# Tenth one-hot table lookup, deeper mark buffering and a PE warm-up step before the first tile's last transpose group

A Trainium2 kernel in raw Bass, reviewed for correctness before it was run.

## The reference

~~~python
import numpy as np
import jax
import jax.numpy as jnp
def _softmax(x, axis=-1):
    return jax.nn.softmax(x, axis=axis)
def _gelu(x):
    return jax.nn.gelu(x, approximate=True)
def _silu(x):
    return jax.nn.silu(x)
def _sigmoid(x):
    return jax.nn.sigmoid(x)
def _layernorm(x, axis=-1, eps=1e-05):
    m = jnp.mean(x, axis=axis, keepdims=True)
    v = jnp.var(x, axis=axis, keepdims=True)
    return (x - m) / jnp.sqrt(v + eps)
def _scatter_add(tgt, idx, src, axis=0):
    return tgt.at[idx].add(src)
def _segment_sum(src, seg, n):
    return jax.ops.segment_sum(src, seg, n)
kernel_name = 'mk_dlrm_tower_d1_rec_r8_637d7f'
def setup_inputs(seed: int=0):
    np.random.seed(seed)
    _w = jnp.asarray
    def _rec_inputs():
        import jax
        import jax.numpy as jnp
        _tk = jax.random.key(seed)
        dense_ctx = jax.random.normal(jax.random.fold_in(_tk, 190), (512, 16), jnp.float32)
        ids = jnp.stack([jax.random.randint(jax.random.fold_in(_tk, 200 + f), (512,), 0, v, jnp.int32) for f, v in enumerate([1250, 1000, 1000, 1250, 12500, 12500, 1250, 125000, 1000, 12500, 1250, 1250, 1000, 1250, 12500, 1000, 12500, 1000, 1000, 1250, 1250, 12500, 1000, 1000, 1250, 1000, 12500])], axis=1)
        tbl_0 = 0.05 * jax.random.normal(jax.random.fold_in(_tk, 500 + 0), (1250, 128), jnp.float32)
        tbl_1 = 0.05 * jax.random.normal(jax.random.fold_in(_tk, 500 + 1), (1000, 128), jnp.float32)
        tbl_2 = 0.05 * jax.random.normal(jax.random.fold_in(_tk, 500 + 2), (1000, 128), jnp.float32)
        tbl_3 = 0.05 * jax.random.normal(jax.random.fold_in(_tk, 500 + 3), (1250, 128), jnp.float32)
        tbl_4 = 0.05 * jax.random.normal(jax.random.fold_in(_tk, 500 + 4), (12500, 128), jnp.float32)
        tbl_5 = 0.05 * jax.random.normal(jax.random.fold_in(_tk, 500 + 5), (12500, 128), jnp.float32)
        tbl_6 = 0.05 * jax.random.normal(jax.random.fold_in(_tk, 500 + 6), (1250, 128), jnp.float32)
        tbl_7 = 0.05 * jax.random.normal(jax.random.fold_in(_tk, 500 + 7), (125000, 128), jnp.float32)
        tbl_8 = 0.05 * jax.random.normal(jax.random.fold_in(_tk, 500 + 8), (1000, 128), jnp.float32)
        tbl_9 = 0.05 * jax.random.normal(jax.random.fold_in(_tk, 500 + 9), (12500, 128), jnp.float32)
        tbl_10 = 0.05 * jax.random.normal(jax.random.fold_in(_tk, 500 + 10), (1250, 128), jnp.float32)
        tbl_11 = 0.05 * jax.random.normal(jax.random.fold_in(_tk, 500 + 11), (1250, 128), jnp.float32)
        tbl_12 = 0.05 * jax.random.normal(jax.random.fold_in(_tk, 500 + 12), (1000, 128), jnp.float32)
        tbl_13 = 0.05 * jax.random.normal(jax.random.fold_in(_tk, 500 + 13), (1250, 128), jnp.float32)
        tbl_14 = 0.05 * jax.random.normal(jax.random.fold_in(_tk, 500 + 14), (12500, 128), jnp.float32)
        tbl_15 = 0.05 * jax.random.normal(jax.random.fold_in(_tk, 500 + 15), (1000, 128), jnp.float32)
        tbl_16 = 0.05 * jax.random.normal(jax.random.fold_in(_tk, 500 + 16), (12500, 128), jnp.float32)
        tbl_17 = 0.05 * jax.random.normal(jax.random.fold_in(_tk, 500 + 17), (1000, 128), jnp.float32)
        tbl_18 = 0.05 * jax.random.normal(jax.random.fold_in(_tk, 500 + 18), (1000, 128), jnp.float32)
        tbl_19 = 0.05 * jax.random.normal(jax.random.fold_in(_tk, 500 + 19), (1250, 128), jnp.float32)
        tbl_20 = 0.05 * jax.random.normal(jax.random.fold_in(_tk, 500 + 20), (1250, 128), jnp.float32)
        tbl_21 = 0.05 * jax.random.normal(jax.random.fold_in(_tk, 500 + 21), (12500, 128), jnp.float32)
        tbl_22 = 0.05 * jax.random.normal(jax.random.fold_in(_tk, 500 + 22), (1000, 128), jnp.float32)
        tbl_23 = 0.05 * jax.random.normal(jax.random.fold_in(_tk, 500 + 23), (1000, 128), jnp.float32)
        tbl_24 = 0.05 * jax.random.normal(jax.random.fold_in(_tk, 500 + 24), (1250, 128), jnp.float32)
        tbl_25 = 0.05 * jax.random.normal(jax.random.fold_in(_tk, 500 + 25), (1000, 128), jnp.float32)
        tbl_26 = 0.05 * jax.random.normal(jax.random.fold_in(_tk, 500 + 26), (12500, 128), jnp.float32)
        _rk = jax.random.fold_in(_tk, 7)
        W_top1 = 0.0521996 * jax.random.normal(jax.random.fold_in(_tk, 801), (367, 512), jnp.float32)
        W_top2 = 0.0441942 * jax.random.normal(jax.random.fold_in(_tk, 802), (512, 256), jnp.float32)
        W_top3 = 0.0625 * jax.random.normal(jax.random.fold_in(_tk, 803), (256, 1), jnp.float32)
        b_top1 = jnp.zeros((512,), jnp.float32)
        b_top2 = jnp.zeros((256,), jnp.float32)
        return (dense_ctx, ids, tbl_0, tbl_1, tbl_2, tbl_3, tbl_4, tbl_5, tbl_6, tbl_7, tbl_8, tbl_9, tbl_10, tbl_11, tbl_12, tbl_13, tbl_14, tbl_15, tbl_16, tbl_17, tbl_18, tbl_19, tbl_20, tbl_21, tbl_22, tbl_23, tbl_24, tbl_25, tbl_26, W_top1, b_top1, W_top2, b_top2, W_top3)
    dense_ctx, ids, tbl_0, tbl_1, tbl_2, tbl_3, tbl_4, tbl_5, tbl_6, tbl_7, tbl_8, tbl_9, tbl_10, tbl_11, tbl_12, tbl_13, tbl_14, tbl_15, tbl_16, tbl_17, tbl_18, tbl_19, tbl_20, tbl_21, tbl_22, tbl_23, tbl_24, tbl_25, tbl_26, W_top1, b_top1, W_top2, b_top2, W_top3 = _rec_inputs()
    def _L0_rec_setup():
        import jax, jax.numpy as jnp
        import numpy as np
        key = jax.random.key(seed)
        B, F, D = (2048, 27, 128)
        inputs = jax.random.normal(key, (B, F, D), dtype=jnp.float32)
        return {'inputs': inputs, 'num_feas': F}
    _L0_rec_all = _L0_rec_setup()
    _L0_rec_in = {k: v for k, v in _L0_rec_all.items() if k in ()}
    del _L0_rec_all
    return {'dense_ctx': dense_ctx, 'ids': ids, 'tbl_0': tbl_0, 'tbl_1': tbl_1, 'tbl_2': tbl_2, 'tbl_3': tbl_3, 'tbl_4': tbl_4, 'tbl_5': tbl_5, 'tbl_6': tbl_6, 'tbl_7': tbl_7, 'tbl_8': tbl_8, 'tbl_9': tbl_9, 'tbl_10': tbl_10, 'tbl_11': tbl_11, 'tbl_12': tbl_12, 'tbl_13': tbl_13, 'tbl_14': tbl_14, 'tbl_15': tbl_15, 'tbl_16': tbl_16, 'tbl_17': tbl_17, 'tbl_18': tbl_18, 'tbl_19': tbl_19, 'tbl_20': tbl_20, 'tbl_21': tbl_21, 'tbl_22': tbl_22, 'tbl_23': tbl_23, 'tbl_24': tbl_24, 'tbl_25': tbl_25, 'tbl_26': tbl_26, 'W_top1': W_top1, 'b_top1': b_top1, 'W_top2': W_top2, 'b_top2': b_top2, 'W_top3': W_top3}
def reference(dense_ctx, ids, tbl_0, tbl_1, tbl_2, tbl_3, tbl_4, tbl_5, tbl_6, tbl_7, tbl_8, tbl_9, tbl_10, tbl_11, tbl_12, tbl_13, tbl_14, tbl_15, tbl_16, tbl_17, tbl_18, tbl_19, tbl_20, tbl_21, tbl_22, tbl_23, tbl_24, tbl_25, tbl_26, W_top1, b_top1, W_top2, b_top2, W_top3):
    import jax
    import jax.numpy as jnp
    def _L0_rec_ref(inputs, num_feas):
        import jax, jax.numpy as jnp
        import numpy as np
        dot_products = jnp.einsum('bnd,bmd->bnm', inputs, inputs)
        r, c = np.tril_indices(num_feas, k=-1)
        flat_interactions = dot_products[:, c, r]
        return flat_interactions
    e = jnp.stack([tbl_0[ids[:, 0]], tbl_1[ids[:, 1]], tbl_2[ids[:, 2]], tbl_3[ids[:, 3]], tbl_4[ids[:, 4]], tbl_5[ids[:, 5]], tbl_6[ids[:, 6]], tbl_7[ids[:, 7]], tbl_8[ids[:, 8]], tbl_9[ids[:, 9]], tbl_10[ids[:, 10]], tbl_11[ids[:, 11]], tbl_12[ids[:, 12]], tbl_13[ids[:, 13]], tbl_14[ids[:, 14]], tbl_15[ids[:, 15]], tbl_16[ids[:, 16]], tbl_17[ids[:, 17]], tbl_18[ids[:, 18]], tbl_19[ids[:, 19]], tbl_20[ids[:, 20]], tbl_21[ids[:, 21]], tbl_22[ids[:, 22]], tbl_23[ids[:, 23]], tbl_24[ids[:, 24]], tbl_25[ids[:, 25]], tbl_26[ids[:, 26]]], axis=1)
    z = _L0_rec_ref(e, 27)
    z = z.reshape(z.shape[0], -1)
    h = jnp.concatenate([z, dense_ctx], axis=1)
    h = jnp.maximum(h @ W_top1 + b_top1, 0.0)
    h = jnp.maximum(h @ W_top2 + b_top2, 0.0)
    y = h @ W_top3
    return y
_drawn_inputs = setup_inputs
def setup_inputs(seed=0):
    import zlib
    import numpy as np
    out = dict(_drawn_inputs(seed))
    spreads = {'b_top1': (0.0, 0.1), 'b_top2': (0.0, 0.1)}
    factors = {}
    for name, (base, spread) in spreads.items():
        noise = np.random.default_rng([zlib.crc32(name.encode()), seed]).standard_normal(out[name].shape)
        drawn = base * np.exp(spread * noise) if base else spread * noise
        out[name] = jnp.asarray(drawn.astype(out[name].dtype))
    for name, factor in factors.items():
        out[name] = (out[name] * factor).astype(out[name].dtype)
    return out
~~~

## The kernel before

This version passed the check below.

~~~python
from contextlib import ExitStack
import concourse.bass as bass
from concourse import mybir
F32 = mybir.dt.float32
F32R = mybir.dt.float32r
I32 = mybir.dt.int32
ALU = mybir.AluOpType
ACT = mybir.ActivationFunctionType
B, F, D = 512, 27, 128
DENSE, H1, H2 = 16, 512, 256
P = 128
STRIP = 32
BANK = 512
M1, M2 = H1 // P, H2 // P
TILES = [(b, P) for b in range(0, B, P)]
ROWS, ROWS_EACH = 1000, 8
TP = ROWS // ROWS_EACH
TP_EVEN = TP // 16 * 16
FOUND = [(1, 0), (2, 0), (8, 0), (12, 0), (15, 128), (17, 128), (18, 128), (22, 128), (23, 256)]
JOBS = [(s0, B - s0) for _, s0 in FOUND]
NEEDED = [len([1 for s0, _ in JOBS if s0 <= b0]) for b0, _ in TILES]
MARK_SIZE = 1024
def chunks(n):
    return 1 << (MARK_SIZE // n).bit_length() - 1
UNITS = [(j, c, c + chunks(n)) for j, (_, n) in enumerate(JOBS) for c in range(0, ROWS_EACH, chunks(n))]
HELPED = 3
BY_ACT = [u for u in UNITS if u[0] < HELPED and u[2] == ROWS_EACH]
BY_DVE = [u for u in UNITS if u not in BY_ACT]
MARK_BUFS, RAW_BUFS, SPLIT_BUFS, ROW_BUFS = 5, 3, 3, 2
def units_of(j):
    return [u for u in UNITS if u[0] == j]
def through(units, j):
    return len([u for u in units if u[0] <= j])
PLACES = [f for f in range(F) if f not in [x for x, _ in FOUND]] + [f for f, _ in FOUND[::-1]]
def place_of(j):
    return F - 1 - j
N_GATHERED = [F - n for n in NEEDED]
SLOTS = max(N_GATHERED)
AT_ID = [sum(N_GATHERED[:i]) for i in range(len(TILES))]
PER_BANK = BANK // P
GROUPS = [[range(g, min(g + PER_BANK, ng)) for g in range(0, ng, PER_BANK)] for ng in N_GATHERED]
TURN_BANKS = 2
K_STEPS = (F - 1) // 2
PAIRS = F * K_STEPS
BLOCKS = -(-(PAIRS + DENSE) // P)
PAIRS_IN = [min(P, PAIRS - c * P) for c in range(BLOCKS)]
K_IN = [min(P, PAIRS + DENSE - c * P) for c in range(BLOCKS)]
DENSE_AT = PAIRS_IN[-1]
PART_BLOCKS = [[0], list(range(1, BLOCKS))]
EARLY = P // K_STEPS + 1
WARM = 5
WARM_FIRST = 4
WARM_SECOND = 5
def steps():
    turns = [[("turn", i, g) for g in range(len(GROUPS[i]))] for i in range(len(TILES))]
    order = []
    first = NEEDED[0]
    for j in range(first):
        order += [("find", j), turns[0].pop(0)]
    order += turns[0]
    for i in range(len(TILES)):
        t = turns[i + 1] if i + 1 < len(TILES) else []
        lo, hi = NEEDED[i], NEEDED[min(i + 1, len(TILES) - 1)]
        cut = [lo + (hi - lo) * x // 3 for x in range(4)]
        f = [[("find", j) for j in range(cut[x], cut[x + 1])] for x in range(3)]
        l2 = [("l2", i - 1)] if 0 < i < len(TILES) - 1 else []
        l3 = [("l3", i - 1)] if i else []
        if i + 1 < len(TILES):
            order += [("gram", i, 0)] + t[:1] + [("gram", i, 1)] + l2 + f[0] + t[1:2] + l3
        else:
            order += [("gram", i, 0)] + l3 + [("gram", i, 1)]
        if i + 1 == len(TILES):
            order += [("warm", WARM)]
        order += [("pairs", i, 0)] + t[2:3] + [("pairs", i, 1)] + f[1]
        if i + 2 < len(TILES):
            order += t[3:4] + f[2] + t[4:] + [("l1", i)]
        else:
            order += [("l1", i)] + t[3:4] + [("l2", i)] + t[4:]
    order += [("l3", i)]
    return order
STEPS = steps()
RING = [s for s in STEPS if s[0] in ("find", "turn")]
FIRST_RING = len([s for s in STEPS[:STEPS.index(("gram", 0, 0))] if s in RING])
TURNS = [s for s in STEPS if s[0] == "turn"]
def marks_order():
    made, used, before = 0, 0, []
    for s in STEPS:
        n = min(len(UNITS), used + MARK_BUFS)
        before.append(UNITS[made:n])
        made = max(made, n)
        if s[0] == "find":
            used += len(units_of(s[1]))
    return before
def build(nc, ids, found_ids, tables, w1, w2, small, denseT, out):
    ctx = ExitStack()
    with ctx:
        def sb(name, shape, dt=F32):
            return ctx.enter_context(nc.sbuf_tensor(name, shape, dt))
        def pb(name, shape):
            return ctx.enter_context(nc.psum_tensor(name, shape, F32))
        def sem(name):
            return ctx.enter_context(nc.semaphore(name))
        ids_sb = sb("ids_sb", [P, sum(N_GATHERED)], I32)
        rows = sb("rows", [P, ROW_BUFS, SLOTS, D])
        rowsT = sb("rowsT", [P, B * F])
        rowsT_f = rowsT[:, :].rearrange("p (b f) -> p f b", f=F)
        raw = sb("raw", [TP, RAW_BUFS, ROWS_EACH * D])
        high = sb("high", [TP, SPLIT_BUFS, ROWS_EACH * D], F32R)
        low = sb("low", [TP, SPLIT_BUFS, ROWS_EACH * D], F32R)
        fids = sb("fids", [len(FOUND), B], I32)
        fids_r = sb("fids_r", [len(FOUND), B], F32R)
        pick = sb("pick", [len(FOUND), len(FOUND), P], F32R)
        row_no_i = sb("row_no_i", [P, ROWS_EACH], I32)
        row_no = sb("row_no", [P, ROWS_EACH])
        away = sb("away", [TP, MARK_SIZE])
        marks = sb("marks", [TP, MARK_BUFS, MARK_SIZE], F32R)
        gram = sb("gram", [P, F + K_STEPS, STRIP])
        pairs = sb("pairs", [P, F, K_STEPS])
        pairs_flat = pairs[:, :, :].rearrange("p a k -> p (a k)")
        zT = sb("zT", [P, BLOCKS, B])
        w1_sb = sb("w1_sb", [P, BLOCKS, H1])
        w2_sb = sb("w2_sb", [P, M1, H2])
        small_sb = sb("small_sb", [P, M1 + M2 + M2])
        b1_sb, b2_sb, w3_sb = small_sb[:, 0:M1], small_sb[:, M1:M1 + M2], small_sb[:, M1 + M2:]
        h1T = sb("h1T", [P, M1, P])
        h2T = sb("h2T", [P, M2, P])
        y_sb = sb("y_sb", [1, B])
        ident = sb("ident", [P, P])
        turn_ps = pb("turn_ps", [P, TURN_BANKS, BANK])
        ids_ps = pb("ids_ps", [P, 2, BANK])
        gram_ps = pb("gram_ps", [P, STRIP, STRIP])
        chain = pb("chain", [P, 2, BANK])
        ids_in = sem("ids_in")
        fids_in = sem("fids_in")
        raw_in = [sem(f"raw_in{r}") for r in range(RAW_BUFS)]
        w1_in = sem("w1_in")
        w2_in = sem("w2_in")
        small_in = sem("small_in")
        dense_in = sem("dense_in")
        ident_zero = sem("ident_zero")
        ident_ready = sem("ident_ready")
        row_no_made = sem("row_no_made")
        row_no_ready = sem("row_no_ready")
        gram_cleared = sem("gram_cleared")
        pick_ready = sem("pick_ready")
        fids_ready = sem("fids_ready")
        row_in = [[sem(f"row_in{r}_{s}") for s in range(SLOTS)] for r in range(ROW_BUFS)]
        high_ready = sem("high_ready")
        low_ready = sem("low_ready")
        spread = sem("spread")
        marked = sem("marked")
        marked_too = sem("marked_too")
        away_ready = sem("away_ready")
        marks_used = sem("marks_used")
        turned = sem("turned")
        taken = sem("taken")
        products = sem("products")
        regrouped = sem("regrouped")
        repeated = sem("repeated")
        early_ready = sem("early_ready")
        late_ready = sem("late_ready")
        paired = sem("paired")
        z_ready = sem("z_ready")
        l1_done = sem("l1_done")
        h1_ready = sem("h1_ready")
        l2_done = sem("l2_done")
        h2_ready = sem("h2_ready")
        l3_done = sem("l3_done")
        y_ready = sem("y_ready")
        out_done = sem("out_done")
        def ring_bank(step):
            e = RING.index(step)
            if e < FIRST_RING and e % (TURN_BANKS + 2) >= TURN_BANKS:
                at = (e % (TURN_BANKS + 2) - TURN_BANKS) * STRIP // 2
                return gram_ps[:, at:at + STRIP // 2, :].rearrange("p g j -> p (g j)")
            return turn_ps[:, e % (TURN_BANKS + 2 if e < FIRST_RING else TURN_BANKS), :]
        def mark_of(unit, c):
            n = JOBS[unit[0]][1]
            return marks[:, UNITS.index(unit) % MARK_BUFS, (c - unit[1]) * n:(c - unit[1] + 1) * n]
        def marks_of(unit):
            j, c0, c1 = unit
            return marks[:, UNITS.index(unit) % MARK_BUFS, 0:(c1 - c0) * JOBS[j][1]].rearrange(
                "p (c b) -> p c b", c=c1 - c0)
        def window(n, a0, a1):
            flat = gram[0:n, :, :].rearrange("p j i -> p (j i)")
            start = flat[:, (a0 + 1) * STRIP + a0:]
            return bass.AP(start.tensor, start.offset,
                           [list(start.ap[0]), [STRIP + 1, a1 - a0], [STRIP, K_STEPS]])
        block = ctx.enter_context(nc.Block())
        @block.sync
        def _(sp):
            sp.dma_start(ids_sb[:, :], ids).then_inc(ids_in, 16)
            sp.dma_start(fids[:, :], found_ids).then_inc(fids_in, 16)
            for k, (f, _) in enumerate(FOUND):
                if k >= RAW_BUFS:
                    sp.wait_ge(low_ready, k - RAW_BUFS + 1)
                whole = tables[f].rearrange("(p r) d -> p (r d)", r=ROWS_EACH)
                for p0, p1 in ((0, TP_EVEN), (TP_EVEN, TP)):
                    sp.dma_start(raw[p0:p1, k % RAW_BUFS, :], whole[p0:p1, :]).then_inc(raw_in[k % RAW_BUFS], 16)
                if k == 1:
                    sp.dma_start(small_sb[:, :], small).then_inc(small_in, 16)
            sp.dma_start(zT[DENSE_AT:DENSE_AT + DENSE, BLOCKS - 1, :], denseT).then_inc(dense_in, 16)
            for c in range(BLOCKS):
                sp.dma_start(w1_sb[0:K_IN[c], c, :], w1[c * P:c * P + K_IN[c], :]).then_inc(w1_in, 16)
            sp.dma_start(w2_sb[:, :, :], w2.rearrange("(m p) n -> p m n", p=P)).then_inc(w2_in, 16)
            sp.wait_ge(y_ready, len(TILES))
            sp.dma_start(out, y_sb[:, :]).then_inc(out_done, 16)
            sp.wait_ge(out_done, 16)
        @block.gpsimd
        def _(pool):
            nc.gpsimd.memset(ident[:, :], 0.0).then_inc(ident_zero, 1)
            pool.wait_ge(ident_zero, 1)
            nc.gpsimd.affine_select(out=ident[:, :], in_=ident[:, :], compare_op=ALU.not_equal, fill=1.0,
                                    base=0, pattern=[[-1, P]], channel_multiplier=1).then_inc(ident_ready, 1)
            nc.gpsimd.iota(row_no_i[:, :], pattern=[[1, ROWS_EACH]], base=0,
                           channel_multiplier=ROWS_EACH).then_inc(row_no_made, 1)
            for i, (_, n) in enumerate(TILES):
                if i == 0:
                    pool.wait_ge(ids_in, 16)
                for s in range(N_GATHERED[i]):
                    if i >= ROW_BUFS and s % PER_BANK == 0:
                        pool.wait_ge(turned, TURNS.index(("turn", i - ROW_BUFS, s // PER_BANK)) + 1)
                    nc.gpsimd.indirect_dma_start(
                        out=rows[0:n, i % ROW_BUFS, s, :], out_offset=None, in_=tables[PLACES[s]],
                        in_offset=bass.IndirectOffsetOnAxis(ap=ids_sb[0:n, AT_ID[i] + s:AT_ID[i] + s + 1], axis=0),
                    ).then_inc(row_in[i % ROW_BUFS][s], 16)
        @block.tensor
        def _(pe):
            def use_ring(step):
                e = RING.index(step)
                banks = TURN_BANKS + 2 if e < FIRST_RING else TURN_BANKS
                if e >= banks:
                    pe.wait_ge(taken, e - banks + 1)
                return ring_bank(step)
            def spread_ids(j):
                b0, n = JOBS[j]
                if j < HELPED:
                    if j >= 2:
                        pe.wait_ge(away_ready, j - 1)
                    nc.tensor.matmul(chain[:, j % 2, 0:n], pick[:, j, :], fids_r[:, b0:b0 + n],
                                     start=True, stop=True)
                if j >= 2:
                    pe.wait_ge(marked, through(BY_DVE, j - 2))
                nc.tensor.matmul(ids_ps[:, j % 2, 0:n], pick[:, j, :], fids_r[:, b0:b0 + n],
                                 start=True, stop=True).then_inc(spread, 1)
            def warm(times):
                for _ in range(times):
                    nc.tensor.matmul(turn_ps[:, 0, 0:P], ident[:, :], ident[:, :], start=True, stop=True)
            pe.wait_ge(ident_ready, 1)
            warm(WARM_FIRST)
            pe.wait_ge(fids_ready, 1)
            pe.wait_ge(pick_ready, 1)
            spread_ids(0)
            spread_ids(1)
            warm(WARM_SECOND)
            pe.wait_ge(gram_cleared, 1)
            in_ring = 0
            for step in STEPS:
                kind, i = step[:2]
                in_ring += kind in ("find", "turn")
                if kind == "find":
                    _, n = JOBS[i]
                    bank = use_ring(step)
                    pe.wait_ge(low_ready, i + 1)
                    for unit in units_of(i):
                        _, c0, c1 = unit
                        if c1 == ROWS_EACH and i + 2 < len(JOBS):
                            spread_ids(i + 2)
                        if unit in BY_ACT:
                            pe.wait_ge(marked_too, BY_ACT.index(unit) + 1)
                        else:
                            pe.wait_ge(marked, BY_DVE.index(unit) + 1)
                        for c in range(c0, c1):
                            for part in (high, low):
                                last = nc.tensor.matmul(
                                    bank[:, 0:n], part[:, i % SPLIT_BUFS, c * D:(c + 1) * D], mark_of(unit, c),
                                    start=c == 0 and part is high, stop=c == ROWS_EACH - 1 and part is low)
                        last.then_inc(marks_used, 1)
                elif kind == "turn":
                    n = TILES[i][1]
                    bank = use_ring(step)
                    for m, s in enumerate(GROUPS[i][step[2]]):
                        pe.wait_ge(row_in[i % ROW_BUFS][s], 16 * (i // ROW_BUFS + 1))
                        last = nc.tensor.transpose(bank[:, m * n:(m + 1) * n],
                                                   rows[0:n, i % ROW_BUFS, s, :], ident[0:n, 0:n])
                    last.then_inc(turned, 1)
                elif kind == "gram":
                    b0, n = TILES[i]
                    half = step[2]
                    if half == 0:
                        pe.wait_ge(taken, in_ring)
                        if i >= 1:
                            pe.wait_ge(regrouped, i)
                    for g in range(half * STRIP // 2, (half + 1) * STRIP // 2):
                        for s in range(n // STRIP):
                            at = (b0 + s * STRIP + g) * F
                            places = rowsT[:, at:at + F]
                            last = nc.tensor.matmul(gram_ps[s * STRIP:s * STRIP + F, g, 0:F], places, places,
                                                    start=True, stop=True)
                    if half == 1:
                        last.then_inc(products, 1)
                elif kind == "pairs":
                    n = TILES[i][1]
                    if step[2] == 0:
                        pe.wait_ge(early_ready, i + 1)
                        if i >= 1:
                            pe.wait_ge(y_ready, i)
                    else:
                        pe.wait_ge(late_ready, i + 1)
                    for c in PART_BLOCKS[step[2]]:
                        last = nc.tensor.transpose(chain[0:PAIRS_IN[c], step[2], c * P:c * P + n],
                                                   pairs_flat[0:n, c * P:c * P + PAIRS_IN[c]],
                                                   ident[0:n, 0:n])
                    last.then_inc(paired, 1)
                elif kind == "l1":
                    b0, n = TILES[i]
                    if i == 0:
                        pe.wait_ge(w1_in, 16 * BLOCKS)
                        pe.wait_ge(dense_in, 16)
                    for m in range(M1):
                        if m >= 2:
                            pe.wait_ge(h1_ready, M1 * i + m - 1)
                        for c in range(BLOCKS):
                            if m == 0 and c < 2:
                                pe.wait_ge(z_ready, 2 * i + c + 1)
                            last = nc.tensor.matmul(chain[:, m % 2, m * P:m * P + n],
                                                    w1_sb[0:K_IN[c], c, m * P:(m + 1) * P],
                                                    zT[0:K_IN[c], c, b0:b0 + n],
                                                    start=c == 0, stop=c == BLOCKS - 1)
                        last.then_inc(l1_done, 1)
                elif kind == "l2":
                    n = TILES[i][1]
                    if i == 0:
                        pe.wait_ge(w2_in, 16)
                    pe.wait_ge(h1_ready, M1 * i + M1 - 1)
                    for m in range(M2):
                        for c in range(M1):
                            if m == 0 and c == M1 - 1:
                                pe.wait_ge(h1_ready, M1 * i + M1)
                            last = nc.tensor.matmul(chain[:, m % 2, m * P:m * P + n],
                                                    w2_sb[:, c, m * P:(m + 1) * P], h1T[:, c, 0:n],
                                                    start=c == 0, stop=c == M1 - 1)
                        last.then_inc(l2_done, 1)
                elif kind == "warm":
                    warm(i)
                elif kind == "l3":
                    n = TILES[i][1]
                    for c in range(M2):
                        pe.wait_ge(h2_ready, M2 * i + c + 1)
                        last = nc.tensor.matmul(chain[0:1, 0, 0:n], w3_sb[:, c:c + 1], h2T[:, c, 0:n],
                                                start=c == 0, stop=c == M2 - 1)
                    last.then_inc(l3_done, 1)
        @block.vector
        def _(dve):
            nc.vector.memset(gram_ps[:, :, :], 0.0).then_inc(gram_cleared, 1)
            dve.wait_ge(ident_ready, 1)
            nc.vector.tensor_copy(pick[:, :, :], ident[0:len(FOUND), 0:len(FOUND)].rearrange("p (k o) -> p k o", o=1)
                                  .to_broadcast([len(FOUND), len(FOUND), P])).then_inc(pick_ready, 1)
            dve.wait_ge(row_no_made, 1)
            nc.vector.tensor_copy(row_no[:, :], row_no_i[:, :]).then_inc(row_no_ready, 1)
            dve.wait_ge(fids_in, 16)
            nc.vector.tensor_copy(fids_r[:, :], fids[:, :]).then_inc(fids_ready, 1)
            dve.wait_ge(row_no_ready, 1)
            def mark(unit):
                j, c0, c1 = unit
                n = JOBS[j][1]
                u = UNITS.index(unit)
                if c0 == 0:
                    dve.wait_ge(spread, j + 1)
                if u >= MARK_BUFS:
                    dve.wait_ge(marks_used, u - MARK_BUFS + 1)
                which = row_no[0:TP, c0:c1].rearrange("p (c o) -> p c o", o=1)
                index = ids_ps[0:TP, j % 2, 0:n].rearrange("p (o b) -> p o b", o=1)
                nc.vector.tensor_tensor(marks_of(unit), index.to_broadcast([TP, c1 - c0, n]),
                                        which.to_broadcast([TP, c1 - c0, n]), ALU.is_equal).then_inc(marked, 1)
                if c0 == 0:
                    dve.wait_ge(high_ready, j + 1)
                    nc.vector.tensor_tensor(low[:, j % SPLIT_BUFS, :], raw[:, j % RAW_BUFS, :],
                                            high[:, j % SPLIT_BUFS, :].bitcast(F32),
                                            ALU.subtract).then_inc(low_ready, 1)
            for (kind, i, *more), units in zip(STEPS, marks_order()):
                for unit in units:
                    if unit in BY_DVE:
                        mark(unit)
                if kind == "gram" and more[0] == 1:
                    n = TILES[i][1]
                    dve.wait_ge(products, i + 1)
                    if i >= 1:
                        dve.wait_ge(late_ready, i)
                    nc.vector.transpose(gram[0:n, 0:F, :], gram_ps[0:n, :, 0:F].rearrange("p s j -> p j s"),
                                        ).then_inc(regrouped, 1)
                    dve.wait_ge(regrouped, i + 1)
                    if i >= 1:
                        dve.wait_ge(paired, 2 * i)
                    nc.vector.tensor_copy(pairs[0:n, 0:EARLY, :], window(n, 0, EARLY)).then_inc(early_ready, 1)
                elif kind == "pairs":
                    b0, n = TILES[i]
                    dve.wait_ge(paired, 2 * i + more[0] + 1)
                    for c in PART_BLOCKS[more[0]]:
                        last = nc.vector.tensor_copy(zT[0:PAIRS_IN[c], c, b0:b0 + n],
                                                     chain[0:PAIRS_IN[c], more[0], c * P:c * P + n])
                    last.then_inc(z_ready, 1)
        @block.scalar
        def _(act):
            def split(k):
                act.wait_ge(raw_in[k % RAW_BUFS], 32 * (k // RAW_BUFS + 1))
                if k >= SPLIT_BUFS:
                    act.wait_ge(marks_used, through(UNITS, k - SPLIT_BUFS))
                nc.scalar.copy(high[:, k % SPLIT_BUFS, :], raw[:, k % RAW_BUFS, :]).then_inc(high_ready, 1)
            def mark(unit):
                j, c0, c1 = unit
                n = JOBS[j][1]
                u = UNITS.index(unit)
                if j == 0:
                    act.wait_ge(row_no_ready, 1)
                act.wait_ge(spread, j + 1)
                if j >= 1:
                    act.wait_ge(marked_too, j)
                for c in range(c0, c1):
                    last = nc.scalar.activation(away[:, (c - c0) * n:(c - c0 + 1) * n], chain[0:TP, j % 2, 0:n],
                                                ACT.Abs, bias=row_no[0:TP, c:c + 1], scale=-1.0)
                last.then_inc(away_ready, 1)
                act.wait_ge(away_ready, j + 1)
                if u >= MARK_BUFS:
                    act.wait_ge(marks_used, u - MARK_BUFS + 1)
                nc.scalar.activation(marks[:, u % MARK_BUFS, 0:(c1 - c0) * n], away[:, 0:(c1 - c0) * n], ACT.Relu,
                                     bias=1.0, scale=-1.0).then_inc(marked_too, 1)
            split(0)
            turns = 0
            for step, units in zip(STEPS, marks_order()):
                kind, i = step[:2]
                for unit in units:
                    if unit[1] == 0 and unit[0] + 1 < len(JOBS):
                        split(unit[0] + 1)
                    if unit in BY_ACT:
                        mark(unit)
                if kind == "find":
                    b0, n = JOBS[i]
                    act.wait_ge(marks_used, through(UNITS, i))
                    nc.scalar.copy(rowsT_f[:, place_of(i), b0:b0 + n],
                                   ring_bank(step)[:, 0:n]).then_inc(taken, 1)
                elif kind == "turn":
                    b0, n = TILES[i]
                    group = GROUPS[i][step[2]]
                    turns += 1
                    act.wait_ge(turned, turns)
                    src = ring_bank(step)[:, 0:len(group) * n]
                    nc.scalar.copy(rowsT_f[:, group[0]:group[-1] + 1, b0:b0 + n],
                                   src.rearrange("p (f b) -> p f b", b=n)).then_inc(taken, 1)
                elif kind == "gram" and step[2] == 1:
                    n = TILES[i][1]
                    act.wait_ge(regrouped, i + 1)
                    nc.scalar.copy(gram[0:n, F:F + K_STEPS, K_STEPS:F],
                                   gram[0:n, 0:K_STEPS, K_STEPS:F]).then_inc(repeated, 1)
                    act.wait_ge(repeated, i + 1)
                    nc.scalar.copy(pairs[0:n, EARLY:F, :], window(n, EARLY, F)).then_inc(late_ready, 1)
                elif kind == "l1":
                    n = TILES[i][1]
                    if i == 0:
                        act.wait_ge(small_in, 16)
                    for m in range(M1):
                        act.wait_ge(l1_done, M1 * i + m + 1)
                        nc.scalar.activation(h1T[:, m, 0:n], chain[:, m % 2, m * P:m * P + n], ACT.Relu,
                                             bias=b1_sb[:, m:m + 1]).then_inc(h1_ready, 1)
                elif kind == "l2":
                    n = TILES[i][1]
                    for m in range(M2):
                        act.wait_ge(l2_done, M2 * i + m + 1)
                        nc.scalar.activation(h2T[:, m, 0:n], chain[:, m % 2, m * P:m * P + n], ACT.Relu,
                                             bias=b2_sb[:, m:m + 1]).then_inc(h2_ready, 1)
                elif kind == "l3":
                    b0, n = TILES[i]
                    act.wait_ge(l3_done, i + 1)
                    nc.scalar.copy(y_sb[0:1, b0:b0 + n], chain[0:1, 0, 0:n]).then_inc(y_ready, 1)
def kernel(**inputs):
    import concourse.bacc as bacc
    import numpy as np
    from concourse.bass_utils import run_bass_kernel_spmd
    order = []
    for a in range(F):
        for k in range(1, K_STEPS + 1):
            low, high = sorted((PLACES[a], PLACES[(a + k) % F]))
            order.append(high * (high - 1) // 2 + low)
    order += range(PAIRS, PAIRS + DENSE)
    ids = np.asarray(inputs["ids"])
    w1 = np.asarray(inputs["W_top1"])
    b1, b2, w3 = (np.asarray(inputs[n]) for n in ("b_top1", "b_top2", "W_top3"))
    arrays = {
        "ids": np.concatenate([ids[b0:b0 + n, PLACES[:ng]] for (b0, n), ng in zip(TILES, N_GATHERED)], axis=1),
        "found_ids": np.ascontiguousarray(ids[:, [f for f, _ in FOUND]].T),
        **{f"tbl_{f}": np.asarray(inputs[f"tbl_{f}"]) for f in range(F)},
        "w1": np.ascontiguousarray(w1[order]),
        "w2": np.asarray(inputs["W_top2"]),
        "small": np.concatenate([x.reshape(-1, P).T for x in (b1, b2, w3)], axis=1),
        "denseT": np.ascontiguousarray(np.asarray(inputs["dense_ctx"]).T),
    }
    nc = bacc.Bacc("TRN2", target_bir_lowering=False, num_devices=1)
    at = {n: nc.dram_tensor(n, a.shape, mybir.dt.from_np(a.dtype), kind="ExternalInput").ap()
          for n, a in arrays.items()}
    out = nc.dram_tensor("y", (1, B), F32, kind="ExternalOutput").ap()
    build(nc, at["ids"], at["found_ids"], [at[f"tbl_{f}"] for f in range(F)],
          at["w1"], at["w2"], at["small"], at["denseT"], out)
    result = run_bass_kernel_spmd(nc, [arrays], core_ids=[0])
    return result.results[0]["y"].reshape(B, 1)
~~~

## The change

The change moves table 25 from per-row gathers to the one-hot matmul path for the last two batch tiles, so the gather queue issues fewer indirect DMAs there. The marks ring grows from five to eight buffers, letting VectorE and ScalarE build marks up to two jobs ahead of TensorE. A burst of six dummy matmuls is placed before the first tile's last group of transposes, so that the PE clock stays up while the last gathered rows arrive.

~~~diff
--- before.py
+++ after.py
@@ -15,9 +15,9 @@
 TILES = [(b, P) for b in range(0, B, P)]
 ROWS, ROWS_EACH = 1000, 8
 TP = ROWS // ROWS_EACH
 TP_EVEN = TP // 16 * 16
-FOUND = [(1, 0), (2, 0), (8, 0), (12, 0), (15, 128), (17, 128), (18, 128), (22, 128), (23, 256)]
+FOUND = [(1, 0), (2, 0), (8, 0), (12, 0), (15, 128), (17, 128), (18, 128), (22, 128), (23, 256), (25, 256)]
 JOBS = [(s0, B - s0) for _, s0 in FOUND]
 NEEDED = [len([1 for s0, _ in JOBS if s0 <= b0]) for b0, _ in TILES]
 MARK_SIZE = 1024
 def chunks(n):
@@ -25,9 +25,10 @@
 UNITS = [(j, c, c + chunks(n)) for j, (_, n) in enumerate(JOBS) for c in range(0, ROWS_EACH, chunks(n))]
 HELPED = 3
 BY_ACT = [u for u in UNITS if u[0] < HELPED and u[2] == ROWS_EACH]
 BY_DVE = [u for u in UNITS if u not in BY_ACT]
-MARK_BUFS, RAW_BUFS, SPLIT_BUFS, ROW_BUFS = 5, 3, 3, 2
+MB = 8
+MARK_BUFS, RAW_BUFS, SPLIT_BUFS, ROW_BUFS = MB, 3, 3, 2
 def units_of(j):
     return [u for u in UNITS if u[0] == j]
 def through(units, j):
     return len([u for u in units if u[0] <= j])
@@ -47,8 +48,9 @@
 K_IN = [min(P, PAIRS + DENSE - c * P) for c in range(BLOCKS)]
 DENSE_AT = PAIRS_IN[-1]
 PART_BLOCKS = [[0], list(range(1, BLOCKS))]
 EARLY = P // K_STEPS + 1
+WARM_ROWS = 6
 WARM = 5
 WARM_FIRST = 4
 WARM_SECOND = 5
 def steps():
@@ -56,9 +58,9 @@
     order = []
     first = NEEDED[0]
     for j in range(first):
         order += [("find", j), turns[0].pop(0)]
-    order += turns[0]
+    order += turns[0][:-1] + [("warm", WARM_ROWS)] + turns[0][-1:]
     for i in range(len(TILES)):
         t = turns[i + 1] if i + 1 < len(TILES) else []
         lo, hi = NEEDED[i], NEEDED[min(i + 1, len(TILES) - 1)]
         cut = [lo + (hi - lo) * x // 3 for x in range(4)]
~~~

## The check

The check is the build for the chip, then a run in the instruction-level simulator with its race detector on. The run must end, and the outputs must be finite and agree with the reference within bounds. The ways it can end:

A. it passes
B. a data race: two accesses to the same memory (SBUF, PSUM or DRAM) that nothing orders, a PSUM bank conflict among them
C. a semaphore race: a wait that different increments can meet, or an increment or clear that is not ordered with a wait and can change what the wait sees
D. deadlock or hang: instructions wait on each other for ever, whether the build finds the cycle, the simulator stops, or the run times out
E. NaN or inf turns up in an output or on the way
F. wrong values: finite, but they differ from the reference by more than the check allows
G. a read of memory that was never written or still holds another tile's data, or an access out of bounds
H. the build refuses the kernel: no space, an operand or instruction that the hardware rules do not allow, or a check of the builder such as low-precision accumulation
I. the chip stops the program with an error

## The review, before the run

**Shapes after the change.** Table 25 has 1000 rows, so `ROWS_EACH = 8` and `TP = 125` fit it. `NEEDED` is [4, 8, 10, 10] and `N_GATHERED` is [23, 19, 17, 17]. The groups per tile stay 6, 5, 5, 5. `PLACES` and the `w1[order]` permutation derive from `FOUND` and stay consistent with `place_of`. Job 9 lands at place 17, and tiles 2 and 3 gather places 0 to 16.

**Space.** `marks` grows by 12 KiB per partition. The SBUF tensors sum to about 186 KiB of the roughly 208 KiB usable. PSUM is unchanged at eight banks. Semaphore count is unchanged.

**Marks ring.** There are 36 units: four for each of jobs 0–7 and two each for jobs 8 and 9. Reuse is guarded by `marks_used, u - MARK_BUFS + 1`, which names exactly the unit eight earlier. Safe.

**Deadlock from running ahead.** The tightest point is `("find", 7)`, where units 32–35 (jobs 8 and 9) are listed together.
- Job 9's mark needs `spread` at 10, issued inside PE's find 7.
- That spread waits for `marked` at 29, which job 7's marks satisfied at the preceding turn step.
- Find 7 itself needs nothing from jobs 8 or 9.
- `split(9)` needs `marks_used` at 28, reached after find 6.

No cycle found.

**Raw, high and low slots.** SP waits on `low_ready`. ScalarE waits on `marks_used` through job k-3, and VectorE's `low` write follows `high_ready`. Safe for k = 9.

**Row buffers.** Tile 2 reuses tile 0's slots after `turned`, and its highest group is 4, which exists. The `row_in` counts of 16 and 32 hold.

**Finds 8 and 9 before tile 2.** Both are in tile 1's part of the order, and `gram` waits for `taken` at `in_ring`. Safe.

**The warm step deserves the least trust.** `warm` always writes `turn_ps[:, 0, 0:P]`, has no wait and is not a ring entry. The old uses were safe. Two come before the ring starts, and the last follows `("gram", 3, 0)`, which waits for every ring entry to be taken.

The new one sits in `turns[0][:-1] + [("warm", WARM_ROWS)] + turns[0][-1:]`. Before it the ring holds find 0, turn 0, find 1, turn 1, find 2, turn 2, find 3, turn 3 and turn 4, which are entries e = 0 to 8. `FIRST_RING` is 10, so these entries rotate over four banks. Entry 8, `("turn", 0, 4)`, has 8 % 4 = 0 and therefore uses `turn_ps[:, 0, :]`.

PE transposes four fields into that bank and increments `turned` to 5. Its next instructions are six matmuls of `ident` by `ident` into columns 0–127 of the same bank.

ScalarE reads that bank in `nc.scalar.copy(rowsT_f[...], src...)` once `act.wait_ge(turned, turns)` passes at 5. It reports completion through `taken` reaching 9.

PE's last wait on `taken` before the warm step is entry 8's own, `e - banks + 1 = 5`. That only shows that entry 4 was drained. The next one, for entry 9, is `taken` at 6 and comes after the warm matmuls. Nothing orders the warm writes after ScalarE's read of entry 8.

This is an unordered PE write against a ScalarE read of the same bytes. It is also the concurrent PSUM bank access that the Trainium skill's "PSUM — Partial Sum Buffer" page calls a collision.

Were the detector silent, place 16 of tile 0 could receive a slice of the identity instead of embedding rows, giving finite wrong values. Waiting for `taken` at 9 before the warm burst, or targeting a bank that is free then, would close it.

**Numerics.** The exact one-hot selection and the high/low split are the same scheme as before.

Chances: A 4%, B 85%, C 1%, D 2%, E 0.5%, F 5%, G 1%, H 1%, I 0.5%.

Forecast: B

## The result

The version failed with a data race.

~~~text
PsumBankConflict: PSUM bank conflict (core 0): Activation READ(turn_ps) and the earlier PE WRITE(turn_ps) both use PSUM bank 0, partitions 0-31, and nothing orders them: the earlier instruction is PE instruction #108 and engine Activation is only synchronized with PE instructions through #102. Two engines may not access one 2048-byte PSUM bank within the same 32-partition quadrant at the same time, reads included and whether or not their bytes overlap (here partitions 0-127 on PE and 0-127 on Activation): the bank is one single-ported RAM per partition and the hardware does not arbitrate. On trn2 the NEFF runs to completion and NRT reports TRAINIUM_NC_ERROR_TYPE_PSUM_COLLISION (NRT_EXEC_COMPLETED_WITH_ERR, code 1004), a colliding read can return corrupted data and a colliding Activation or DVE write is mostly dropped; measured for every pairing of a PE write, an Activation read or write and a DVE read or write in one block, clean across quadrants and across banks. Order the two with a semaphore wait, or put them on different banks. (neuron-cc's scheduler fences such pairs, in a pass concourse does not run; Tile serializes the accesses to each PSUM bank.)
Prior Instruction I-500 :  PE Matmult out=[dt.float32@turn_ps_set:[[1024, 128], [1, 128]]] in=[dt.float32@ident_set:[[128, 128], [1, 128]], dt.float32@ident_set:[[128, 128], [1, 128]]] start_tensor_calc=True stop_tensor_calc=True tile_size=(128, 128) tile_position=(0, 0) 
Current Instruction I-1633 : ACT TensorCopy wait:S[turned]>=5 out=[dt.float32@rowsT_set+16:[[13824, 128], [1, 4], [27, 128]]] in=[dt.float32@turn_ps_set:[[1024, 128], [1, 512]]]  update:S[taken]++1
~~~

## The repair

A later version passed the same check. Against the failing version:

~~~diff
--- before.py
+++ after.py
@@ -59,7 +59,7 @@
     first = NEEDED[0]
     for j in range(first):
         order += [("find", j), turns[0].pop(0)]
-    order += turns[0][:-1] + [("warm", WARM_ROWS)] + turns[0][-1:]
+    order += turns[0][:-1] + turns[0][-1:]
     for i in range(len(TILES)):
         t = turns[i + 1] if i + 1 < len(TILES) else []
         lo, hi = NEEDED[i], NEEDED[min(i + 1, len(TILES) - 1)]
@@ -83,6 +83,7 @@
 STEPS = steps()
 RING = [s for s in STEPS if s[0] in ("find", "turn")]
 FIRST_RING = len([s for s in STEPS[:STEPS.index(("gram", 0, 0))] if s in RING])
+LAST_FIRST_TURN = ("turn", 0, len(GROUPS[0]) - 1)
 TURNS = [s for s in STEPS if s[0] == "turn"]
 def marks_order():
     made, used, before = 0, 0, []
@@ -245,16 +246,16 @@
                     pe.wait_ge(marked, through(BY_DVE, j - 2))
                 nc.tensor.matmul(ids_ps[:, j % 2, 0:n], pick[:, j, :], fids_r[:, b0:b0 + n],
                                  start=True, stop=True).then_inc(spread, 1)
-            def warm(times):
+            def warm(times, bank):
                 for _ in range(times):
-                    nc.tensor.matmul(turn_ps[:, 0, 0:P], ident[:, :], ident[:, :], start=True, stop=True)
+                    nc.tensor.matmul(bank[:, 0:P], ident[:, :], ident[:, :], start=True, stop=True)
             pe.wait_ge(ident_ready, 1)
-            warm(WARM_FIRST)
+            warm(WARM_FIRST, turn_ps[:, 0, :])
             pe.wait_ge(fids_ready, 1)
             pe.wait_ge(pick_ready, 1)
             spread_ids(0)
             spread_ids(1)
-            warm(WARM_SECOND)
+            warm(WARM_SECOND, turn_ps[:, 0, :])
             pe.wait_ge(gram_cleared, 1)
             in_ring = 0
             for step in STEPS:
@@ -281,6 +282,8 @@
                 elif kind == "turn":
                     n = TILES[i][1]
                     bank = use_ring(step)
+                    if step == LAST_FIRST_TURN:
+                        warm(WARM_ROWS, bank)
                     for m, s in enumerate(GROUPS[i][step[2]]):
                         pe.wait_ge(row_in[i % ROW_BUFS][s], 16 * (i // ROW_BUFS + 1))
                         last = nc.tensor.transpose(bank[:, m * n:(m + 1) * n],
@@ -344,7 +347,7 @@
                                                     start=c == 0, stop=c == M1 - 1)
                         last.then_inc(l2_done, 1)
                 elif kind == "warm":
-                    warm(i)
+                    warm(i, turn_ps[:, 0, :])
                 elif kind == "l3":
                     n = TILES[i][1]
                     for c in range(M2):
~~~

## Which parts matter

Each of these was run through the same check:

- only the part of the repair at lines 62 to 62 (from `order += turns[0][:-1] + [("warm", WARM_ROWS)] + turns[0][-1:]`) of the failing version: passed the check
- only the part of the repair at lines 86 to 86 (from `TURNS = [s for s in STEPS if s[0] == "turn"]`) of the failing version: failed with a data race, as before

## Why

The fault is the new step in `order += turns[0][:-1] + [("warm", WARM_ROWS)] + turns[0][-1:]` together with the body of `warm`. That body writes `turn_ps[:, 0, 0:P]` every time, waits for nothing and takes no place in the ring.

Four jobs are found before tile 0 (`NEEDED[0]` is 4), and tile 0 has six turn groups. The ring entries before the step are find 0, turn 0, find 1, turn 1, find 2, turn 2, find 3, turn 3 and turn 4, which are e = 0 to 8. `FIRST_RING` is 10, so the entries rotate over four banks. Entry 8, `("turn", 0, 4)`, gets 8 % 4 = 0, which is `turn_ps[:, 0, :]`, the bank that `warm` writes.

The events on TensorE and ScalarE are these:

- For entry 8 PE waits for `taken` to reach 5, which shows that entries 0 to 4 were drained, entry 4 being the bank's previous user, and says nothing of entry 8.
- PE transposes places 16 to 19 into the bank, and the last transpose raises `turned` to 5.
- PE goes straight on to six matmuls of `ident` by `ident` into columns 0 to 127 of that bank.
- ScalarE passes `turned` at 5 and reads all 512 columns of the bank. Its `taken` increment for this entry is the ninth, and PE does not wait for it before the burst.

The message fits piece by piece. The reader waits for `S[turned]>=5`, writes `rowsT_set+16` and reads 512 columns. The writer has `ident_set` for both operands and 128 output columns. ScalarE is synchronized with PE through #102, and the conflicting write is #108. The difference of six equals `WARM_ROWS`, so #108 fits the last matmul of the burst.

In the repair, the hunk at line 62 removes the misplaced step. Run alone it passed, so it is sufficient. That run kept table 25, `MB = 8` and all the other changed lines, so none of those causes a failure in this check. It removes the unordered write itself, so it is a cure. It also drops the burst.

The `LAST_FIRST_TURN` definition run alone failed as before. Without the later hunks nothing uses it.

The other hunks put the burst back in an ordered place. `warm` takes a bank, and for `("turn", 0, 5)` it runs after `bank = use_ring(step)`. That is entry 9, 9 % 4 = 1, so the bank is `turn_ps[:, 1, :]`, and `use_ring` has waited for `taken` at 6, which covers entry 5, that bank's previous user. The group's transposes then overwrite columns 0 to 127 in PE order before `turned` rises, so ScalarE never reads a dummy product.

The three calls that pass `turn_ps[:, 0, :]` only keep the old target under the new signature. Two run before the ring starts. The third follows `("gram", 3, 0)`, which waits for every entry to be taken.

The later hunks without line 62 were not run. By the code, the step would still write bank 0 too early. No run measures the burst's effect on speed.

## On a chip

Yes, on the code and the Trainium skill's "PSUM — Partial Sum Buffer" page: if the matmuls overlap ScalarE's read of the same bank and partitions, the chip reports a collision (status 1004) and the read mostly returns wrong data. If ScalarE starts after the burst has finished, there is no collision, but place 16 of tile 0 is read as the identity matrix. Which of the two would happen was not run.

## The review in hindsight

The review named the fault, the bank and the letter. The deciding step was to treat `warm` as a writer of a fixed bank outside the ring, and then to count ring entries up to the new step: "Entry 8, `("turn", 0, 4)`, has 8 % 4 = 0 and therefore uses `turn_ps[:, 0, :]`."

It then checked what PE had last waited for. The wait for `taken` at 5 covers entry 4 and not entry 8. The tool's `S[turned]>=5` and its offset of 16 in `rowsT` are the same reader that the review described.

Its checks of the tenth job, the deeper marks ring and the slots also held, since the run with only line 62 repaired kept those changes and passed. Its second remedy, a bank that is free at that point, is in substance what the full repair does. Its first, waiting for `taken` at 9, was not run. No real flaw in its reasoning stands out.

## What to carry to other kernels

When a helper that writes a fixed PSUM bank gains a new call site, work out from the ring arithmetic which entry owns that bank there and whether its reader has finished. A dummy matmul is a real write, and its result being unused does not exempt it from ordering. A wait taken for an entry's own reuse shows that the ring was drained through the bank's previous occupant, not that the entry just written was. In the version that passed, the filler runs after a ring slot's own wait and before the transposes that overwrite its columns. Elsewhere, check that the filler writes no bank but that slot's, that the slot's real writes cover every column the filler touched, and that the reader is signalled after those writes.
